# A change to a kernel

A Trainium2 kernel in raw Bass. Each change is traced through the code before it is run; then its result is given, and at the end why.

## The inputs

From the reference program:

~~~python
kernel_name = 'mk_conv_attn_hybrid_d2_conv_nhwc256_r4_64897f'
~~~

The reference program's inputs, by name, type and shape:

~~~text
x: float32 [8, 16, 16, 64]
L0_conv_dw_w: float32 [3, 3, 1, 64]
L0_conv_dw_b: float32 [64]
L0_conv_om_w: float32 [64, 216]
L0_conv_om_b: float32 [216]
L0_conv_vp_w: float32 [64, 64]
L0_conv_vp_b: float32 [64]
L0_conv_op_w: float32 [64, 64]
L1_attn_Wq: float32 [64, 64]
L1_attn_bq: float32 [64]
L1_attn_Wk: float32 [64, 64]
L1_attn_bk: float32 [64]
L1_attn_Wv: float32 [64, 64]
L1_attn_bv: float32 [64]
L1_ffn_gate_w: float32 [64, 16]
L1_ffn_gate_b: float32 [16]
L1_ffn_w1: float32 [16, 64, 128]
L1_ffn_w2: float32 [16, 64, 128]
L1_ffn_w3: float32 [16, 128, 64]
~~~

## The kernel

This version passes the check below. Parts that the changes do not touch are left out, as marked.

~~~python
from contextlib import ExitStack
import concourse.bass as bass
from concourse import mybir
F32 = mybir.dt.float32
F32R = mybir.dt.float32r
BF16 = mybir.dt.bfloat16
ALU = mybir.AluOpType
ACT = mybir.ActivationFunctionType
AX_X = mybir.AxisListType.X
P = 128
IMAGES, H, W, C = 8, 16, 16, 64
PIX = H * W
TT = IMAGES * PIX // P
TPI = PIX // P
# ... lines 15 to 18 left out
QUART = 4
DUO = 2
DUOS = GROUPS // DUO
QUARTETS = GROUPS // QUART
COLS = TAPS * PIX
BANK = 512
# ... lines 25 to 31 left out
EXPERTS, HIDDEN = 16, 128
SCALE = float(C) ** -0.5
GN_EPS, LN_EPS = 1e-5, 1e-5
def wait(eng, sem, value):
    if isinstance(value, int) and value <= 0:
        return
    eng.wait_ge(sem, value)
def count(eng, value):
    return value if isinstance(value, int) else eng.snap(value)
def spread(ap, dim, n):
    ap = ap.unsqueeze(dim)
    return ap.broadcast_to([n if k == dim else size for k, size in enumerate(ap.shape)])
KEEP = {"pair": P, "fold": QUARTETS * 32, "vp_w": C, "vp_bias": C, "rows": DUO, "op_w": C, "dw": TAPS, "dw_bias": 1}
# ... lines 45 to 52 left out
def conv_stage(nc, d, t_tok):
    with ExitStack() as ctx:
        def sb(name, shape, dt=F32, where=ctx):
            return where.enter_context(nc.sbuf_tensor(name, shape, dt))
        def sem(name):
            return ctx.enter_context(nc.semaphore(name))
        keep = sb("keep", [P, KEEP_COLS])
        at = dict(zip(KEEP, columns(KEEP)))
        pair = keep[:, at["pair"]]
        fold = keep[:, at["fold"]].rearrange("p (q c) -> p q c", q=QUARTETS)
        vp_f = keep[:, at["vp_w"]]
        vp_bias = keep[:, at["vp_bias"]]
        rows = keep[:, at["rows"]]
# ... lines 66 to 68 left out
        rep = sb("rep", [P, QUART, P], F32R)
# ... lines 70 to 111 left out
        rep_f = start[:, ahead["rep"]].rearrange("p (j c) -> p j c", j=QUART)
# ... lines 113 to 116 left out
        ps_a = [ctx.enter_context(nc.psum_tensor(f"ps_a{i}", [P, BANK], F32)) for i in range(2)]
        ps_d = ctx.enter_context(nc.psum_tensor("ps_d", [P, BANK], F32))
        ps_m = [ctx.enter_context(nc.psum_tensor(f"ps_m{i}", [P, BANK], F32)) for i in range(2)]
# ... lines 120 to 181 left out
        def _(sp):
            for half in range(2):
                n = slice(half * IMAGES // 2, (half + 1) * IMAGES // 2)
                sp.dma_start(x_turned[:, n, :, :],
                             d["x_turned"].rearrange("c (n y x) -> c n y x", y=H, x=W)[:, n, :, :])\
                  .then_inc(x_in[half], 16)
            sp.dma_start(keep[:, :], d["keep"]).then_inc(keep_in, 16)
            sp.dma_start(start[:, :], d["start"]).then_inc(start_in, 16)
            sp.dma_start(place_f[96:99, :], d["place"]).then_inc(place_in, 16)
            sp.dma_start(t_tok[:, :, :], xview).then_inc(tokens_in, 16)
            def fill(n, par):
                made = count(sp, PAIRS * (n + 1))
                free = [count(sp, CPI * (n - 1) + CPQ * (q + 1)) for q in range(QUARTETS)]
                wait(sp, b_low, made)
                for q in range(QUARTETS):
                    wait(sp, a_ready, free[q])
                    for part, src in enumerate((a_h, a_l)):
                        sp.dma_start(ma[q][64 * part:64 * part + 64, :, :].bitcast(F32),
                                     src[64 * q:64 * q + 64, :, :].bitcast(F32)).then_inc(ma_filled[q], 16)
                    for m in (2 * q, 2 * q + 1):
                        for r in range(4):
                            src = (b_h, b_l)[r % 2][par]
                            sp.dma_start(mb[m][32 * r:32 * r + 32, :, :].bitcast(F32),
# ... lines 205 to 207 left out
            with sp.Fori(1, IMAGES // 2) as it:
# ... lines 209 to 211 left out
        def _(pe):
            wait(pe, keep_in, 16)
            wait(pe, chan_stats, IMAGES)
            pe.matmul(ps_m[0][:, 0:IMAGES], pair, chan[:, :, 0], start=True, stop=True).then_inc(pair_sums, 1)
            wait(pe, gn_steps, 4)
            pe.matmul(ps_m[0][:, IMAGES:2 * IMAGES], pair, gvar[:, :], start=True, stop=True)\
              .then_inc(pair_sums, 1)
            def positions(k, kind, par, signal):
                for c, tap in enumerate(range(2 * k, min(2 * k + 2, TAPS))):
# ... lines 221 to 226 left out
                    mm = pe.matmul(out, place[0:99, j, :, :].rearrange("p g x -> p (g x)"), grid[0:99, :],
                                   start=False, stop=True)
                mm.then_inc(signal, 1)
# ... lines 230 to 246 left out
            def job_v(half, n):
# ... lines 248 to 254 left out
                for y in range(H // 2):
                    for w, first in ((vp_h, True), (vp_l, False)):
                        mm = pe.matmul(ps_m[half][:, y * C:(y + 1) * C],
                                       xrep[:, y, :, :].rearrange("p r x -> p (r x)"), w[:, :],
                                       start=first, stop=not first)
                mm.then_inc(v_ps, 1)
            def job_out(i, free_sem, free):
                wait(pe, d_copied, i + 1)
                wait(pe, free_sem, free)
                for t in range(TPI):
                    for h in range(2):
                        mm = pe.matmul(ps_m[1][:, t * C:(t + 1) * C],
                                       d_sb[:, h * PIX + t * P:h * PIX + (t + 1) * P], op_w,
                                       start=h == 0, stop=h == 1)
                mm.then_inc(out_ps, 1)
# ... lines 270 to 274 left out
            def sample_x(c, i):
# ... lines 276 to 282 left out
                for col, j, tap, n in segments(c):
                    out = ps_t[c % TRING][:, col:col + n * PIX]
                    mm = pe.matmul(out, vt[:, QUART * q + j, :, :].rearrange("p y c -> p (y c)"),
                                   mb[2 * q + j // DUO][:, tap:tap + n, :].rearrange("p t x -> p (t x)"),
                                   start=True, stop=True)
                mm.then_inc(t_ready, 1)
            def replicate_a(c, i):
# ... lines 290 to 293 left out
                for col, j, tap, n in segments(c):
                    mm = pe.matmul(ps_a[c % 2][:, col:col + n * PIX], rep[:, j, :],
                                   ma[q][:, tap:tap + n, :].rearrange("p t x -> p (t x)"),
                                   start=True, stop=True)
                mm.then_inc(a_ready, 1)
            def reduce_chunks(r, i, par):
# ... lines 300 to 302 left out
                for c in range(SUM * r, SUM * (r + 1)):
                    for col, j, tap, n in segments(c):
                        mm = pe.matmul(ps_d[32 * j:32 * j + 32, 0:n * PIX],
                                       fold[:, c // CPQ, :], product(c, par)[:, col:col + n * PIX],
                                       start=c < QUART, stop=c >= CPI - 2, skip_group_check=True)
                mm.then_inc(reduced, 1)
            def image(i, par, made):
                n, npar = i + 1, 1 - par
                first_image = isinstance(i, int) and i == 0
                for c in range(CPI):
# ... lines 313 to 315 left out
                    if made and k is not None:
# ... lines 317 to 347 left out
        def _(act):
            replicated = lambda t: spread(t[:, :, :].rearrange("p g j -> p j g"), 3, 16)
            wait(act, keep_in, 16)
            act.activation(vp_h[:, :], vp_f, ACT.Copy).then_inc(w_act, 1)
            wait(act, start_in, 16)
            act.activation(om_hf[:, :, :], om_f, ACT.Copy).then_inc(w_act, 1)
            act.activation(om_h[:, :, :, :], replicated(om_f), ACT.Copy).then_inc(w_act, 1)
            act.activation(grid[:, :], grid_f, ACT.Copy).then_inc(w_act, 1)
            wait(act, w_dve, 1)
            act.activation(om_l[:, :, :, :], replicated(om_lf), ACT.Copy).then_inc(w_act, 1)
# ... lines 358 to 365 left out
            act.activation(place[96:99, :, :, :].rearrange("p j g x -> p (j g x)"), place_f[96:99, :],
                           ACT.Copy).then_inc(place_done, 1)
            act.activation(rep[:, :, :], rep_f, ACT.Copy).then_inc(w_act, 1)
            def xd_split(n, par):
# ... lines 370 to 372 left out
                act.activation(xd[par][:, :], conv[:, :, :].rearrange("p y x -> p (y x)"), ACT.Copy)\
                   .then_inc(xd_high, 1)
            def x_split(n):
                wait(act, v_ps, 2 * n)
                act.activation(x_parts[:, :, :], inner(n), ACT.Copy).then_inc(x_high, 1)
            def x_rep(half, n, quarters=(0, 1)):
                wait(act, x_low, n + 1)
                wait(act, v_ps, 2 * n + half)
                for s in quarters:
                    y = 8 * half + 4 * s
                    act.activation(xrep[:, 4 * s:4 * s + 4, :, :],
                                   spread(x_parts[:, y:y + 4, :].bitcast(F32), 2, 8), ACT.Copy)\
# ... lines 385 to 401 left out
            def high_part_a(k, n, par):
                wait(act, a_full, PAIRS * n + k + 1)
                act.activation(a_h[:, pair_cols(k), :], a_l[:, pair_cols(k), :].bitcast(F32), ACT.Copy)\
                   .then_inc(a_high, 1)
            def high_part_b(k, n, par):
                wait(act, x_hat, PAIRS * n + k + 1)
                act.activation(b_h[par][:, pair_cols(k), :], b_l[par][:, pair_cols(k), :].bitcast(F32), ACT.Copy)\
                   .then_inc(b_high, 1)
            def v_split(half, n):
                wait(act, v_done, 2 * n + half + 1)
                wait(act, vt_ready, 4 * n)
                act.activation(v_parts[:, 8 * half:8 * half + 8, :, :].rearrange("p y g c -> p y (g c)"),
                               v_sb[:, :, :], ACT.Copy).then_inc(v_high, 1)
            def tables(q, n):
                wait(act, v_low, 2 * n + 2)
                wait(act, t_ready, CPI * (n - 1) + CPQ * (q + 1))
                for g in range(DUO):
                    groups = slice(QUART * q + g, QUART * (q + 1), DUO)
                    act.activation(vt[:, groups, :, :],
                                   v_parts[:, :, groups, :].bitcast(F32).rearrange("p y g c -> p g y c"),
                                   ACT.Copy, scale=rows[:, g:g + 1]).then_inc(vt_ready, 1)
            def copy_a(c, i):
                wait(act, a_ready, CPI * i + c + 1)
                wait(act, weighted, CPI * i + c - AREP + 1)
                act.activation(a_rep[c % AREP][:, :], ps_a[c % 2][:, :], ACT.Copy).then_inc(a_copied, 1)
            def copy_d(i):
                wait(act, reduced, SPI * (i + 1))
                wait(act, out_ps, i)
                act.activation(d_sb[:, :], ps_d[:, :], ACT.Copy).then_inc(d_copied, 1)
            def image(i, par, made, ahead):
                n, npar = i + 1, 1 - par
                for c in range(CPI):
# ... lines 434 to 451 left out
                    for half, quarter, at in ((0, 0, 13), (0, 1, 15), (1, 0, 21), (1, 1, 22)):
                        if made and c == at:
# ... lines 454 to 484 left out
        def _(dve):
# ... lines 486 to 496 left out
            dve.tensor_tensor(gdev[:, :], chan[:, :, 0], gmean[:, :], ALU.subtract).then_inc(gn_steps, 1)
            wait(dve, gn_steps, 2)
            dve.tensor_tensor(gsq[:, :], gdev[:, :], gdev[:, :], ALU.mult).then_inc(gn_steps, 1)
            wait(dve, gn_steps, 3)
            dve.tensor_tensor(gvar[:, :], gsq[:, :], chan[:, :, 1], ALU.add).then_inc(gn_steps, 1)
            wait(dve, pair_sums, 2)
            dve.tensor_scalar(gvar_eps[:, :], ps_m[0][:, IMAGES:2 * IMAGES], GN_EPS, None, ALU.add).then_inc(gn_steps, 1)
            wait(dve, w_act, 2)
            dve.tensor_tensor(om_lf[:, :, :], om_f, om_hf[:, :, :].bitcast(F32), ALU.subtract).then_inc(w_dve, 1)
            dve.tensor_tensor(vp_l[:, :], vp_f, vp_h[:, :].bitcast(F32), ALU.subtract).then_inc(w_dve, 1)
            wait(dve, start_in, 16)
            dve.tensor_copy(bias_s[:, 0, :, :], bias_f).then_inc(bias_steps, 1)
            for part in range(2):
                wait(dve, bias_steps, 2 * part + 1)
                dve.tensor_tensor(bias_f, bias_f, bias_s[:, part, :, :], ALU.subtract)\
# ... lines 512 to 519 left out
            dve.scalar_tensor_tensor(out=gshift[:, :], in0=gmean[:, :], scalar=-1.0, in1=grstd[:, :],
                                     op0=ALU.mult, op1=ALU.mult).then_inc(gn_steps, 1)
            wait(dve, bias_steps, 8)
            dve.tensor_copy(place[0:96, :, :, :],
                            spread(bias_sel[0:96, :, :].rearrange("p g j -> p j g"), 3, 16))\
               .then_inc(place_done, 1)
            def tap_step(tap, n):
# ... lines 527 to 532 left out
                if tap == 0:
                    dve.tensor_scalar(conv[:, :, :], src, dw[:, 0:1], dw_bias[:, 0:1],
                                      ALU.mult, ALU.add).then_inc(taps_done, 1)
                else:
                    dve.scalar_tensor_tensor(out=conv[:, :, :], in0=src, scalar=dw[:, tap:tap + 1],
                                             in1=conv[:, :, :], op0=ALU.mult, op1=ALU.add)\
                       .then_inc(taps_done, 1)
            def hat_y(k, n, par):
                wait(dve, y_abs, PAIRS * n + k + 1)
                v = a_l[:, pair_cols(k), :].bitcast(F32)
                dve.tensor_scalar(v, v, 1.0, 1.0, ALU.min, ALU.subtract).then_inc(y_hat, 1)
            def masked(k, n, par):
# ... lines 545 to 548 left out
                dve.tensor_tensor(v, ps_m[(3 * k + 1) % 2][:, 0:w], v, ALU.mult).then_inc(a_full, 1)
            def hat_x(k, n, par):
                wait(dve, x_abs, PAIRS * n + k + 1)
                v = b_l[par][:, pair_cols(k), :].bitcast(F32)
                dve.tensor_scalar(v, v, 1.0, 1.0, ALU.min, ALU.subtract).then_inc(x_hat, 1)
            def v_out(half, n):
                wait(dve, v_ps, 2 * n + half + 1)
                wait(dve, v_low, 2 * n + half)
                dve.tensor_tensor(v_sb[:, :, :], ps_m[half][:, :].rearrange("p (y c) -> p y c", c=C),
                                  spread(vp_bias, 1, 8), ALU.add).then_inc(v_done, 1)
            def weight(c, i, par):
# ... lines 560 to 562 left out
                dve.tensor_tensor(product(c, par)[:, :], ps_t[c % TRING][:, :], a_rep[c % AREP][:, :], ALU.mult)\
                   .then_inc(weighted, 1)
            def residual(i):
                wait(dve, out_ps, i + 1)
                t = t_tok[:, bass.ds(TPI * i, TPI), :].rearrange("p t c -> p (t c)")
                dve.tensor_tensor(t, ps_m[1][:, 0:TPI * C], t, ALU.add).then_inc(t_done, 1)
            def image(i, par, made, ahead):
                n, npar = i + 1, 1 - par
                for c in range(CPI):
                    weight(c, i, par)
                    k, kind = job_at(c)
                    if made and k is not None:
# ... lines 575 to 601 left out
        def _(pool):
# ... lines 603 to 607 left out
            def xd_low(n, par):
                wait(pool, v_low, 2 * n)
                wait(pool, xd_high, n + 1)
                pool.tensor_tensor(xd[par][64:P, :], conv[64:P, :, :].rearrange("p y x -> p (y x)"),
                                   xd[par][64:P, :].bitcast(F32), ALU.subtract).then_inc(xd_ready, 1)
            def low_parts(k, n, par):
# ... lines 614 to 616 left out
                for full, high, high_done, low_done in ((a_l, a_h, a_high, a_low),
                                                        (b_l[par], b_h[par], b_high, b_low)):
                    wait(pool, high_done, PAIRS * n + k + 1)
                    pool.tensor_tensor(full[:, pair_cols(k), :], full[:, pair_cols(k), :].bitcast(F32),
                                       high[:, pair_cols(k), :].bitcast(F32), ALU.subtract).then_inc(low_done, 1)
            def x_rest(n):
                wait(pool, xd_ready, min(n + 1, IMAGES) if isinstance(n, int) else n + 1)
                wait(pool, x_high, n + 1)
                pool.tensor_tensor(x_parts[64:P, :, :], inner(n)[64:P, :, :],
                                   x_parts[64:P, :, :].bitcast(F32), ALU.subtract).then_inc(x_low, 1)
            def v_rest(half, n):
# ... lines 628 to 632 left out
                pool.tensor_tensor(parts, v_sb[64:P, :, :], parts.bitcast(F32), ALU.subtract).then_inc(v_low, 1)
# ... lines 634 to 646 left out
            for k in range(PAIRS):
                low_parts(k, 0, 0)
            v_rest(0, 0)
            v_rest(1, 0)
            xd_low(1, 1)
            image(0, 0, True, True)
            image(1, 1, True, True)
            with pool.Fori(1, IMAGES // 2 - 1) as it:
                for par in range(2):
                    image(2 * it + par, par, True, True)
# ... lines 657 to 669 stand in the diff
            return ctx.enter_context(nc.sbuf_tensor(name, shape, dt))
        def ps(name):
            return ctx.enter_context(nc.psum_tensor(name, [P, BANK], F32))
        def sem(name):
            return ctx.enter_context(nc.semaphore(name))
        two = range(2)
        pack = sb("attention_pack", [P, ATTENTION_COLS])
        at = {n: pack[:, cols] for n, cols in zip(ATTENTION, columns(ATTENTION))}
        ident, q_bias, k_bias = at["ident"], at["q_bias"], at["k_bias"]
        SPLIT = ("q_w", "k_w", "v_w", "gate_w")
# ... lines 680 to 685 left out
        stats = [sb(f"ln_stats{s}", [P, TPI, 6]) for s in two]
        moments = [sb(f"ln_moments{s}", [P, TPI, 2]) for s in two]
        var_eps = [sb(f"ln_var{s}", [P, TPI]) for s in two]
        rstd = [sb(f"ln_rstd{s}", [P, TPI]) for s in two]
        normed = [sb(f"ln_out{s}", [P, TPI, 2, C]) for s in two]
        xs = [sb(f"xs{s}", [P, PIX], F32R) for s in two]
# ... lines 692 to 694 left out
        v_sb = sb("v_tok", [P, TPI, C])
# ... lines 696 to 699 left out
        rsum = sb("prob_rsum", [P, TPI])
        prob_t = sb("prob_t", [P, TPI, PIX])
        logit = sb("logit", [P, TPI, EXPERTS])
        ltop = sb("logit_max", [P, TPI])
        nltop = sb("logit_nmax", [P, TPI])
        gexp = sb("gexp", [P, TPI, EXPERTS + 6])
        grest = sb("grest", [P, TPI, EXPERTS + 6])
        top8 = sb("top8", [P, TPI, 8])
        top2 = sb("top2", [P, TPI, 8])
        gsel = sb("gsel", [P, TPI, EXPERTS])
# ... lines 710 to 739 stand in the diff
        piece_high = sem("piece_high")
        piece_low = sem("piece_low")
        ln_stat = [sem(f"ln_stat{s}") for s in two]
        ln_pow = [sem(f"ln_pow{s}") for s in two]
        ln_done = [sem(f"ln_done{s}") for s in two]
        x_ps = [sem(f"x_ps{s}") for s in two]
        x_high = [sem(f"x_high{s}") for s in two]
        x_low = [sem(f"x_low{s}") for s in two]
        qk_ps = sem("qk_ps")
        v_ps = sem("v_ps2")
# ... lines 750 to 759 left out
        rsum_done = sem("rsum_done")
        o_ps = sem("o_ps")
        res_done = sem("res_done")
        xf_done = sem("xf_done")
        g_ps = sem("g_ps")
        g_step = sem("g_step")
        g_exp = sem("g_exp")
        d_step = sem("d_step")
        h1_ps = sem("h1_ps")
        h2_ps = sem("h2_ps")
# ... lines 770 to 776 stand in the diff
        TOP_STEPS = 9
        out_view = out.rearrange("n h w c -> (n h w) c").rearrange("(t p) c -> p t c", p=P)
        def duet_at(r, slot):
            p = DUETS * (r - FIRST) + slot
            return p if 0 <= p < DUETS * IMAGES else None
        def adds(p):
            return p - (p + DUETS - 1) // DUETS
        def stages(r):
            return [n if 0 <= n < IMAGES else None for n in (r, r - 1, r - 2)]
        def piece_at(r, slot):
            places = [(a, b) for a in (1, 2) for b in (2, 3, 6, 7)]
            return places.index((r, slot)) if (r, slot) in places else None
        block = ctx.enter_context(nc.Block())
# ... lines 790 to 799 stand in the diff
        @block.vector
        def _(dve):
            def ln_stats(s, i):
                if s:
                    wait(dve, res_done, TPI * (i + 1))
                for t in range(TPI):
                    dve.bn_stats(stats[s][:, t, :], t_tok[:, TPI * i + t, :]).then_inc(ln_stat[s], 1)
                wait(dve, ln_stat[s], 5 * i + 2)
                for t in range(TPI):
                    dve.bn_aggr(moments[s][:, t, :], stats[s][:, t, :]).then_inc(ln_stat[s], 1)
                wait(dve, ln_stat[s], 5 * i + 4)
                dve.tensor_scalar(var_eps[s][:, :], moments[s][:, :, 1], LN_EPS, None, ALU.add)\
                   .then_inc(ln_stat[s], 1)
            def ln_apply(s, i):
                wait(dve, ln_pow[s], i + 1)
                wait(dve, x_ps[s], i)
                for t in range(TPI):
                    op = dve.tensor_scalar(normed[s][:, t, :, :], spread(t_tok[:, TPI * i + t, :], 1, 2),
                                           moments[s][:, t, 0:1], rstd[s][:, t:t + 1],
                                           ALU.subtract, ALU.mult)
                op.then_inc(ln_done[s], 1)
            def x_split(s, i):
                wait(dve, x_high[s], i + 1)
                dve.tensor_tensor(xs[s][64:P, :], ps_x[s][64:P, :], xs[s][64:P, :].bitcast(F32), ALU.subtract)\
                   .then_inc(x_low[s], 1)
            def qkv_low(i):
                wait(dve, k_high, i + 1)
                dve.scalar_tensor_tensor(out=q_s[64:P, :], in0=ps_qk[64:P, 0, :], scalar=q_bias[64:P, :],
                                         in1=q_s[64:P, :].bitcast(F32), op0=ALU.add, op1=ALU.subtract)\
                   .then_inc(q_low, 1)
                dve.scalar_tensor_tensor(out=k_l[:, :], in0=ps_qk[:, 1, :], scalar=k_bias,
                                         in1=k_h[:, :].bitcast(F32), op0=ALU.add, op1=ALU.subtract)\
# ... lines 832 to 834 left out
                dve.tensor_tensor(v_sb[:, :, :], ps_v, spread(at["v_bias"], 1, TPI), ALU.add).then_inc(v_done, 1)
            def score_max(i):
# ... lines 837 to 840 left out
                dve.tensor_scalar(ntop[:, :], top[:, :], -SCALE, None, ALU.mult).then_inc(max_step, 1)
            def add_values(i):
# ... lines 843 to 846 left out
                for t in range(TPI):
                    tok = t_tok[:, TPI * i + t, :]
                    dve.scalar_tensor_tensor(out=tok, in0=ps_o[:, t, :], scalar=rsum[:, t:t + 1], in1=tok,
                                             op0=ALU.mult, op1=ALU.add).then_inc(res_done, 1)
            def gate_logits(i):
                wait(dve, g_ps, i + 1)
                dve.tensor_tensor(logit[:, :, :], ps_logit.rearrange("p (t e) -> p t e", t=TPI),
                                  spread(at["gate_bias"], 1, TPI), ALU.add).then_inc(g_step, 1)
# ... lines 855 to 857 left out
                dve.tensor_scalar(nltop[:, :], ltop[:, :], -1.0, None, ALU.mult).then_inc(g_step, 1)
            def top_two(i):
                wait(dve, g_exp, TPI * (i + 1))
                base = TOP_STEPS * i
                for t in range(TPI):
                    dve.max(top8[:, t, :], gexp[:, t, 0:EXPERTS]).then_inc(d_step, 1)
                wait(dve, d_step, base + 2)
                dve.tensor_copy(top2[:, :, 0:2], top8[:, :, 0:2]).then_inc(d_step, 1)
                dve.tensor_tensor(tsum[:, :], top8[:, :, 0], top8[:, :, 1], ALU.add).then_inc(d_step, 1)
                wait(dve, d_step, base + 4)
                for t in range(TPI):
                    dve.match_replace(grest[:, t, :], top2[:, t, :], gexp[:, t, :], 0.0).then_inc(d_step, 1)
                dve.reciprocal(trec[:, :], tsum[:, :]).then_inc(d_step, 1)
                wait(dve, d_step, base + 7)
# ... lines 872 to 879 stand in the diff
                wait(dve, y_ps, u // 2 - 1)
# ... lines 881 to 924 stand in the diff
                        ln_stats(1, attend)
                    if slot == 6 and project is not None:
# ... lines 927 to 941 stand in the diff
                pool.tensor_tensor(rstd[s][:, :], var_eps[s][:, :], minus_half[:, :], ALU.pow)\
                    .then_inc(ln_pow[s], 1)
            def keep_x(i):
# ... lines 945 to 963 stand in the diff
                pool.tensor_tensor(w_l[w][:, e:e + PIECE, :], w_f[w][:, e:e + PIECE, :],
                                   w_h[w][:, e:e + PIECE, :].bitcast(F32), ALU.subtract).then_inc(piece_low, 1)
            for r in range(ROUNDS):
                project, attend, gate = stages(r)
                for slot in range(SLOTS):
# ... lines 969 to 975 stand in the diff
                    if slot == 5 and attend is not None:
                        power(1, attend)
                    if piece_at(r, slot) is not None:
                        low_piece(piece_at(r, slot))
            add(DUETS * IMAGES - 2)
            add(DUETS * IMAGES - 1)
        @block.scalar
        def _(act):
            wait(act, pack_in, 16)
            act.activation(pack_h[:, :], pack[:, 0:split_cols], ACT.Copy).then_inc(w_high, 1)
            def high(s, i):
                wait(act, x_ps[s], i + 1)
                if s:
                    wait(act, xf_done, i)
                    wait(act, g_ps, i)
                else:
                    wait(act, v_ps, i)
                act.activation(xs[s][:, :], ps_x[s][:, :], ACT.Copy).then_inc(x_high[s], 1)
# ... lines 994 to 1005 left out
            def copy_p(i):
                wait(act, p_ps, i + 1)
                wait(act, o_ps, i)
                act.activation(prob_t[:, :, :], ps_p, ACT.Copy).then_inc(p_done, 1)
            def gate_exp(i):
                wait(act, g_step, 3 * i + 3)
                wait(act, d_step, TOP_STEPS * i)
                for t in range(TPI):
                    act.activation(gexp[:, t, 0:EXPERTS], logit[:, t, :], ACT.Exp, bias=nltop[:, t:t + 1])\
                       .then_inc(g_exp, 1)
            def high_piece(k):
                w, e = k // 4, PIECE * (k % 4)
# ... lines 1018 to 1023 stand in the diff
                act.activation(gated[u % 2][:, :], ps_h1[u % 2][:, 0:PIX], ACT.Silu).then_inc(silu_done, 1)
            for r in range(ROUNDS):
# ... lines 1026 to 1039 stand in the diff
                    if slot == 4 and project is not None:
# ... lines 1041 to 1055 stand in the diff
                    mm = pe.transpose(ps_x[s][:, t * P:(t + 1) * P],
                                      normed[s][:, t, :, :].rearrange("p a c -> p (a c)"), ident)
                mm.then_inc(x_ps[s], 1)
            def project_qkv(i):
                wait(pe, x_low[0], i + 1)
                wait(pe, q_low, i)
                wait(pe, k_low, i)
                wait(pe, p_done, i)
                for c, n in enumerate(("q_w", "k_w")):
                    for w, first in ((wh[n], True), (wl[n], False)):
                        mm = pe.matmul(ps_qk[:, c, :], w, xs[0][:, :], start=first, stop=not first)
                mm.then_inc(qk_ps, 1)
                for t in range(TPI):
                    for w, first in ((wh["v_w"], True), (wl["v_w"], False)):
                        mm = pe.matmul(ps_v[:, t, :], xs[0][:, t * P:(t + 1) * P], w,
                                       start=first, stop=not first)
                mm.then_inc(v_ps, 1)
            def scores(i):
# ... lines 1074 to 1076 left out
                for t in range(TPI):
                    for k, first in ((k_h, True), (k_l, False)):
                        mm = pe.matmul(ps_s[:, t, :], q_s[:, t * P:(t + 1) * P], k[:, :],
                                       start=first, stop=not first)
                mm.then_inc(s_ps, 1)
            def turn_p(i):
                wait(pe, exp_done, TPI * (i + 1))
                for t in range(TPI):
                    for k in range(TPI):
                        mm = pe.transpose(ps_p[:, k, t * P:(t + 1) * P], prob[:, t, k * P:(k + 1) * P], ident)
                mm.then_inc(p_ps, 1)
            def values(i):
# ... lines 1089 to 1091 left out
                for t in range(TPI):
                    for k in range(TPI):
                        mm = pe.matmul(ps_o[:, t, :], prob_t[:, k, t * P:(t + 1) * P], v_sb[:, k, :],
                                       start=k == 0, stop=k == TPI - 1)
                mm.then_inc(o_ps, 1)
            def gate_product(i):
                wait(pe, x_low[1], i + 1)
                for t in range(TPI):
                    for w, first in ((wh["gate_w"], True), (wl["gate_w"], False)):
                        mm = pe.matmul(ps_logit[:, t * EXPERTS:(t + 1) * EXPERTS],
                                       xs[1][:, t * P:(t + 1) * P], w, start=first, stop=not first)
                mm.then_inc(g_ps, 1)
            def hidden_products(u):
                n, e = u // EXPERTS, u % EXPERTS
                tokens = xf[:, PIX * n:PIX * (n + 1)]
                if e == 0:
                    wait(pe, xf_done, n + 1)
                if n == 0 and e % PIECE == 0:
                    wait(pe, piece_low, 4 + e // PIECE + 1)
                wait(pe, silu_done, u - 1)
                for w, first in ((w_h[0], True), (w_l[0], False)):
                    mm = pe.matmul(ps_h1[u % 2][:, 0:PIX], w[:, e, :], tokens, start=first, stop=not first)
                mm.then_inc(h1_ps, 1)
                wait(pe, hidden_done, u - 1)
# ... lines 1116 to 1132 stand in the diff
                    p = duet_at(r, slot)
                    if p is not None:
                        hidden_products(2 * p)
# ... lines 1136 to 1156 stand in the diff
    for r in range(P):
        pair[r, r] = pair[r, r ^ 1] = 0.5
    fold = np.zeros((P, QUARTETS, 32), np.float32)
    for q in range(QUARTETS):
        for c in range(GC):
            fold[c::GC, q, GC * q + c] = 1.0
    rep = np.zeros((P, QUART, P), np.float32)
    for j in range(QUART):
        for y in range(16):
            rep[16 * j + y, j, GC * y:GC * y + GC] = rep[64 + 16 * j + y, j, GC * y:GC * y + GC] = 1.0
    rows = (np.arange(P)[:, None] // 16 % DUO == np.arange(DUO)).astype(np.float32)
    grid = np.zeros((P, H, W), np.float32)
    grid[[0, 32, 64, 96]] = 1.0
    grid[97] = np.arange(H)[:, None]
    grid[98] = np.arange(W)[None, :]
    place = np.zeros((3, OMJ, GROUPS, 16), np.float32)
    at = np.arange(16)
    for tap in range(TAPS):
        place[0, 2 * tap] = tap % 3 - 1 - at
# ... lines 1176 to 1182 stand in the diff
    rows = lambda v: np.ascontiguousarray(np.repeat(v.reshape(1, -1), P, 0))
    twice = lambda a: np.ascontiguousarray(np.concatenate([a, a], 0))
    op = f["L0_conv_op_w"].reshape(QUARTETS, QUART, GC, C)
    op_w = np.zeros((QUART, 32, C), op.dtype)
    for q in range(QUARTETS):
        op_w[:, GC * q:GC * q + GC] = op[q]
    om_b = np.zeros((P, GROUPS * OMJ), f["L0_conv_om_b"].dtype)
    om_b[[0, 32, 64]] = f["L0_conv_om_b"]
    four = lambda m: np.ascontiguousarray(np.tile(m, (2, 2)))
    return {
        "q_w": four(f["L1_attn_Wq"].T), "k_w": four(f["L1_attn_Wk"].T), "v_w": twice(f["L1_attn_Wv"].T),
        "q_bias": twice(f["L1_attn_bq"].reshape(C, 1)), "k_bias": twice(f["L1_attn_bk"].reshape(C, 1)),
        "v_bias": rows(f["L1_attn_bv"]), "gate_w": twice(f["L1_ffn_gate_w"]), "gate_bias": rows(f["L1_ffn_gate_b"]),
        "w1": twice(f["L1_ffn_w1"].transpose(1, 0, 2).reshape(C, -1)),
        "w2": twice(f["L1_ffn_w2"].transpose(1, 0, 2).reshape(C, -1)),
        "w3": np.ascontiguousarray(f["L1_ffn_w3"].transpose(1, 0, 2).reshape(HIDDEN, -1)),
        "x": f["x"], "x_turned": twice(f["x"].reshape(-1, C).T),
        "dw": twice(f["L0_conv_dw_w"].reshape(TAPS, C).T), "dw_bias": twice(f["L0_conv_dw_b"].reshape(C, 1)),
        "om_w": twice(f["L0_conv_om_w"]), "om_b": om_b, "vp_w": twice(f["L0_conv_vp_w"]),
        "vp_bias": rows(f["L0_conv_vp_b"]), "op_w": op_w.reshape(P, C),
    }
def packed(arrays, np):
    packs = {"keep": KEEP, "start": START, "attention": ATTENTION}
    members = {name for pack in packs.values() for name in pack}
    side = {p: np.ascontiguousarray(np.concatenate([arrays[n] for n in pack], 1)) for p, pack in packs.items()}
    return {**{n: a for n, a in arrays.items() if n not in members}, **side}
def program(nc, d, out, until=3):
    with ExitStack() as ctx:
        t_tok = ctx.enter_context(nc.sbuf_tensor("t_tok", [P, TT, C], F32))
        conv_stage(nc, d, t_tok)
        if until > 1:
            token_stage(nc, d, out, t_tok)
# ... lines 1215 to 1218 left out
        def _(sp):
            sp.dma_start(out.rearrange("n h w c -> (n h w) c").rearrange("(t p) c -> p t c", p=P),
                         t_tok[:, :, :]).then_inc(stored, 16)
            sp.wait_ge(stored, 16)
def kernel(**inputs):
    import numpy as np
    import concourse.bacc as bacc
    from concourse.bass_utils import run_bass_kernel_spmd
    arrays = packed({**laid_out(inputs, np), **shape_arrays(np)}, np)
    nc = bacc.Bacc("TRN2", target_bir_lowering=False, num_devices=1)
    d = {name: nc.dram_tensor(f"in_{name}", a.shape, mybir.dt.from_np(a.dtype), kind="ExternalInput").ap()
         for name, a in arrays.items()}
    out = nc.dram_tensor("out", (IMAGES, H, W, C), F32, kind="ExternalOutput").ap()
# ... lines 1232 to 1234 left out
~~~

## The check

Each version is built for the chip and then run in the instruction-level simulator with its race detector on. The run must end, and the outputs must be finite and agree with the reference within bounds. A version can fail by a data race, a semaphore race, a deadlock, NaN or inf, wrong values, a read of memory that it has not written, or a refusal by the build. The simulator fills memory that was never written with NaN and refuses most reads of bytes that still belong to an earlier tile.

## Change 1, to the kernel above

~~~diff
--- before.py
+++ after.py
@@ -657,13 +657,14 @@
             image(IMAGES - 2, 0, True, False)
             image(IMAGES - 1, 1, False, False)
 ATTENTION = {"q_w": P, "k_w": P, "v_w": C, "gate_w": EXPERTS, "ident": P, "q_bias": 1, "k_bias": 1,
-             "v_bias": C, "gate_bias": EXPERTS}
+             "v_bias": C, "gate_bias": EXPERTS, "join": C}
 ATTENTION_COLS = sum(ATTENTION.values())
 def token_stage(nc, d, out, t_tok):
     SLOTS = 8
     DUETS = EXPERTS // 2
     FIRST = 3
     ROUNDS = FIRST + IMAGES
+    FINISH = 4
     PIECE = EXPERTS // 4
     with ExitStack() as ctx:
         def sb(name, shape, dt=F32):
@@ -710,30 +711,37 @@
         tsum = sb("tsum", [P, TPI])
         trec = sb("trec", [P, TPI])
         xf = sb("xf", [P, IMAGES * PIX], F32R)
-        dispatch = sb("dispatch", [P, TT, EXPERTS])
+        spaced = sb("spaced", [P, TPI, P])
+        dispatch = sb("dispatch", [P, IMAGES * PIX], F32R)
+        select_f = sb("select_f", [P, DUETS, P])
+        select = sb("select", [P, DUETS, P], F32R)
         w_f = [sb(f"w{k}_f", [P, EXPERTS, HIDDEN]) for k in (1, 2)]
         w_h = [sb(f"w{k}_h", [P, EXPERTS, HIDDEN], F32R) for k in (1, 2)]
         w_l = [sb(f"w{k}_l", [P, EXPERTS, HIDDEN], F32R) for k in (1, 2)]
         w3 = sb("w3", [P, EXPERTS, C])
         gated = [sb(f"gated{b}", [P, PIX]) for b in two]
         hidden = [sb(f"hidden{b}", [P, PIX]) for b in range(4)]
-        share = [sb(f"share{b}", [P, 2, TPI, C]) for b in two]
-        total = [sb(f"total{b}", [P, 2, TPI, C]) for b in two]
+        factor = [sb(f"factor{b}", [P, PIX]) for b in two]
+        share = [sb(f"share{b}", [P, PIX]) for b in two]
+        total = [sb(f"total{b}", [P, PIX]) for b in two]
         ps_xv = ps("ps_xv")
         ps_x = [ps_xv[:, 0:PIX], None]
         ps_v = ps_xv[:, PIX:PIX + TPI * C].rearrange("p (t c) -> p t c", t=TPI)
         ps_qk = ps_s = ps_p = ps("ps_qk")[:, :].rearrange("p (w x) -> p w x", w=TPI)
         ps_oxg = ps("ps_oxg")
-        ps_x[1] = ps_oxg[:, 0:PIX]
+        ps_x[1] = ps_d = ps_oxg[:, 0:PIX]
         ps_o = ps_oxg[:, PIX:PIX + TPI * C].rearrange("p (t c) -> p t c", t=TPI)
         ps_logit = ps_oxg[:, PIX + TPI * C:PIX + TPI * (C + EXPERTS)]
         ps_h1 = [ps(f"ps_h1{b}") for b in two]
         ps_h2 = [ps(f"ps_h2{b}") for b in two]
-        ps_y = ps("ps_y")[:, :].rearrange("p (e t c) -> p e t c", e=4, t=TPI)[:, 0:2, :, :]
+        ps_yf = ps("ps_yf")
+        ps_y, ps_f, ps_z = ps_yf[:, 0:PIX], ps_yf[:, PIX:2 * PIX], ps_yf[:, 0:TPI * C]
         pack_in = sem("pack_in")
         w1_in = sem("w1_in")
         w2_in = sem("w2_in")
         w3_in = sem("w3_in")
+        select_in = sem("select_in")
+        select_done = sem("select_done")
         cleared = sem("cleared2")
         w_high = sem("w_high")
         w_low = sem("w_low")
@@ -770,7 +778,12 @@
         silu_done = sem("silu_done")
         hidden_done = sem("hidden_done")
         y_ps = sem("y_ps")
+        d_ps = sem("d_ps")
+        d_high = sem("d_high")
+        d_low = sem("d_low")
+        factor_done = sem("factor_done")
         weighed = sem("weighed")
+        z_ps = sem("z_ps")
         added = sem("added")
         finished = sem("finished")
         stored = sem("stored")
@@ -790,10 +803,11 @@
         @block.sync
         def _(sp):
             sp.dma_start(pack[:, :], d["attention"]).then_inc(pack_in, 16)
-            for w, name, arrived in ((w_f[0], "w1", w1_in), (w_f[1], "w2", w2_in), (w3, "w3", w3_in)):
-                sp.dma_start(w[:, :, :], d[name].rearrange("p (e h) -> p e h", e=EXPERTS)).then_inc(arrived, 16)
+            for w, name, arrived in ((w_f[0], "w1", w1_in), (w_f[1], "w2", w2_in), (w3, "w3", w3_in),
+                                     (select_f, "select", select_in)):
+                sp.dma_start(w[:, :, :], d[name].rearrange("p (e h) -> p e h", e=w.shape[1])).then_inc(arrived, 16)
             for n in range(0, IMAGES, 2):
-                wait(sp, finished, 2 * (n + 2))
+                wait(sp, finished, n + 2)
                 sp.dma_start(out_view[:, TPI * n:TPI * (n + 2), :],
                              t_tok[:, TPI * n:TPI * (n + 2), :]).then_inc(stored, 16)
             wait(sp, stored, 16 * IMAGES // 2)
@@ -872,8 +886,15 @@
                 dve.tensor_tensor(gsel[:, :, :], gexp[:, :, 0:EXPERTS], grest[:, :, 0:EXPERTS], ALU.subtract)\
                    .then_inc(d_step, 1)
                 wait(dve, d_step, base + 8)
-                dve.tensor_tensor(dispatch[:, TPI * i:TPI * (i + 1), :], gsel[:, :, :],
-                                  spread(trec[:, :], 2, EXPERTS), ALU.mult).then_inc(d_step, 1)
+                wait(dve, d_ps, i)
+                rows = spaced[:, :, 0:64].rearrange("p t (a e) -> p t a e", a=2)[:, :, :, 0:EXPERTS]
+                dve.tensor_tensor(rows, spread(gsel[:, :, :], 2, 2), spread(spread(trec[:, :], 2, 2), 3, EXPERTS),
+                                  ALU.mult).then_inc(d_step, 1)
+            def dispatch_low(i):
+                wait(dve, d_high, i + 1)
+                rows = dispatch[32:32 + EXPERTS, PIX * i:PIX * (i + 1)]
+                dve.tensor_tensor(rows, ps_d[32:32 + EXPERTS, :], rows.bitcast(F32), ALU.subtract)\
+                   .then_inc(d_low, 1)
             def hide(u):
                 wait(dve, silu_done, u + 1)
                 wait(dve, h2_ps, u + 1)
@@ -881,44 +902,49 @@
                 dve.tensor_tensor(hidden[u % 4][:, :], ps_h2[u % 2][:, 0:PIX], gated[u % 2][:, :], ALU.mult)\
                    .then_inc(hidden_done, 1)
             def weigh(p):
-                n, e = p // DUETS, 2 * (p % DUETS)
+                n = p // DUETS
                 wait(dve, y_ps, p + 1)
-                if e == 0:
-                    wait(dve, d_step, TOP_STEPS * (n + 1))
-                    wait(dve, finished, 2 * (n - 1))
+                wait(dve, factor_done, p + 1)
+                if p % DUETS == 0:
+                    wait(dve, z_ps, n - 1)
                     target = total[n % 2]
                 else:
                     wait(dve, added, adds(p - 1))
                     target = share[p % 2]
-                weights = dispatch[:, TPI * n:TPI * (n + 1), e:e + 2].rearrange("p t e -> p e t")
-                dve.tensor_tensor(target[:, :, :, :], ps_y, spread(weights, 3, C), ALU.mult).then_inc(weighed, 1)
+                dve.tensor_tensor(target[:, :], ps_y, factor[p % 2][:, :], ALU.mult).then_inc(weighed, 1)
+            def finish(n):
+                wait(dve, z_ps, n + 1)
+                tokens = t_tok[:, TPI * n:TPI * (n + 1), :].rearrange("p t c -> p (t c)")
+                dve.tensor_tensor(tokens, ps_z, tokens, ALU.add).then_inc(finished, 1)
             wait(dve, pack_in, 16)
             wait(dve, w_high, 1)
             dve.tensor_tensor(pack_l[:, :], pack[:, 0:split_cols], pack_h[:, :].bitcast(F32), ALU.subtract)\
                .then_inc(w_low, 1)
-            wait(dve, cleared, 4)
+            wait(dve, cleared, 5)
             for r in range(ROUNDS):
                 project, attend, gate = stages(r)
                 for slot in range(SLOTS):
                     p = duet_at(r, slot)
                     if p is not None:
+                        if slot == FINISH and p > DUETS:
+                            finish(p // DUETS - 1)
                         if p >= 2:
                             weigh(p - 2)
                         hide(2 * p)
                         hide(2 * p + 1)
-                    if slot == 0 and gate is not None:
+                    if slot == 1 and gate is not None:
                         x_split(1, gate)
                     if slot == 0 and project is not None:
                         ln_stats(0, project)
-                    if slot == 1 and attend is not None:
+                    if slot == 0 and attend is not None:
                         score_max(attend)
-                    if slot == 1 and gate is not None:
+                    if slot == 3 and gate is not None:
                         gate_logits(gate)
                     if slot == 2 and project is not None:
                         ln_apply(0, project)
                     if slot == 4 and project is not None:
                         x_split(0, project)
-                    if slot == 4 and gate is not None:
+                    if slot == 5 and gate is not None:
                         top_two(gate)
                     if slot == 5 and attend is not None:
                         add_values(attend)
@@ -927,15 +953,19 @@
                         qkv_low(project)
                     if slot == 7 and attend is not None:
                         ln_apply(1, attend)
+                    if slot == 7 and gate is not None:
+                        dispatch_low(gate)
             weigh(DUETS * IMAGES - 2)
             weigh(DUETS * IMAGES - 1)
+            finish(IMAGES - 1)
         @block.gpsimd
         def _(pool):
             pool.memset(minus_half[:, :], -0.5).then_inc(cleared, 1)
             pool.memset(gexp[:, :, EXPERTS:EXPERTS + 6], -1.0).then_inc(cleared, 1)
             pool.memset(top2[:, :, :], -1.0).then_inc(cleared, 1)
             pool.memset(grest[:, :, :], 0.0).then_inc(cleared, 1)
-            wait(pool, cleared, 4)
+            pool.memset(spaced[:, :, :], 0.0).then_inc(cleared, 1)
+            wait(pool, cleared, 5)
             def power(s, i):
                 wait(pool, ln_stat[s], 5 * (i + 1))
                 wait(pool, ln_done[s], i)
@@ -945,19 +975,11 @@
                 wait(pool, x_low[1], i + 1)
                 pool.tensor_copy(xf[:, PIX * i:PIX * (i + 1)], xs[1][:, :].bitcast(F32)).then_inc(xf_done, 1)
             def add(p):
-                n = p // DUETS
-                sums = total[n % 2]
-                wait(pool, weighed, p + 1)
                 if p % DUETS:
+                    sums = total[p // DUETS % 2]
+                    wait(pool, weighed, p + 1)
                     wait(pool, added, adds(p))
-                    pool.tensor_tensor(sums[:, :, :, :], sums[:, :, :, :], share[p % 2][:, :, :, :], ALU.add)\
-                        .then_inc(added, 1)
-                if p % DUETS == DUETS - 1:
-                    tokens = t_tok[:, TPI * n:TPI * (n + 1), :]
-                    wait(pool, added, adds(p + 1))
-                    for e in range(2):
-                        wait(pool, finished, 2 * n + e)
-                        pool.tensor_tensor(tokens, tokens, sums[:, e, :, :], ALU.add).then_inc(finished, 1)
+                    pool.tensor_tensor(sums[:, :], sums[:, :], share[p % 2][:, :], ALU.add).then_inc(added, 1)
             def low_piece(k):
                 w, e = k // 4, PIECE * (k % 4)
                 wait(pool, piece_high, k + 1)
@@ -969,7 +991,7 @@
                     p = duet_at(r, slot)
                     if p is not None and p >= 2:
                         add(p - 2)
-                    if slot == 0 and gate is not None:
+                    if slot == 1 and gate is not None:
                         keep_x(gate)
                     if slot == 0 and project is not None:
                         power(0, project)
@@ -1018,6 +1040,13 @@
                 wait(act, (w1_in, w2_in)[w], 16)
                 act.activation(w_h[w][:, e:e + PIECE, :], w_f[w][:, e:e + PIECE, :], ACT.Copy)\
                    .then_inc(piece_high, 1)
+            def dispatch_high(i):
+                wait(act, d_ps, i + 1)
+                act.activation(dispatch[:, PIX * i:PIX * (i + 1)], ps_d, ACT.Copy).then_inc(d_high, 1)
+            def copy_factor(p):
+                wait(act, y_ps, p + 1)
+                wait(act, weighed, p - 1)
+                act.activation(factor[p % 2][:, :], ps_f, ACT.Copy).then_inc(factor_done, 1)
             def silu(u):
                 wait(act, h1_ps, u + 1)
                 wait(act, hidden_done, u - 1)
@@ -1026,14 +1055,16 @@
                 project, attend, gate = stages(r)
                 for slot in range(SLOTS):
                     p = duet_at(r, slot)
-                    if slot == 0 and gate is not None:
-                        high(1, gate)
                     if p is not None:
+                        if p >= 2:
+                            copy_factor(p - 2)
                         silu(2 * p)
                         silu(2 * p + 1)
-                    if slot == 2 and attend is not None:
+                    if slot == 1 and attend is not None:
                         exps(attend)
-                    if slot == 2 and gate is not None:
+                    if slot == 1 and gate is not None:
+                        high(1, gate)
+                    if slot == 4 and gate is not None:
                         gate_exp(gate)
                     if slot == 3 and attend is not None:
                         copy_p(attend)
@@ -1041,15 +1072,24 @@
                         high(0, project)
                     if slot == 6 and project is not None:
                         qk_high(project)
+                    if slot == 7 and gate is not None:
+                        dispatch_high(gate)
                     if piece_at(r, slot) is not None:
                         high_piece(piece_at(r, slot))
+                    if (r, slot) == (0, 7):
+                        wait(act, select_in, 16)
+                        act.activation(select[:, :, :], select_f[:, :, :], ACT.Copy).then_inc(select_done, 1)
+            copy_factor(DUETS * IMAGES - 2)
+            copy_factor(DUETS * IMAGES - 1)
         @block.tensor
         def _(pe):
             wait(pe, pack_in, 16)
             wait(pe, w_low, 1)
-            wait(pe, cleared, 4)
+            wait(pe, cleared, 5)
             def turn(s, i):
                 wait(pe, ln_done[s], i + 1)
+                if s:
+                    wait(pe, d_low, i)
                 if s == 0:
                     wait(pe, v_done, i)
                 for t in range(TPI):
@@ -1116,17 +1156,35 @@
                 for w, first in ((w_h[1], True), (w_l[1], False)):
                     mm = pe.matmul(ps_h2[u % 2][:, 0:PIX], w[:, e, :], tokens, start=first, stop=not first)
                 mm.then_inc(h2_ps, 1)
+            def turn_dispatch(i):
+                wait(pe, d_step, TOP_STEPS * (i + 1))
+                wait(pe, res_done, TPI * min(i + 2, IMAGES))
+                for t in range(TPI):
+                    mm = pe.transpose(ps_d[:, t * P:(t + 1) * P], spaced[:, t, :], ident)
+                mm.then_inc(d_ps, 1)
             def output(p):
+                n = p // DUETS
                 if p == 0:
                     wait(pe, w3_in, 16)
+                    wait(pe, select_done, 1)
+                if p % DUETS == 0:
+                    wait(pe, d_low, n + 1)
+                wait(pe, weighed, p)
+                wait(pe, finished, (p - FINISH) // DUETS)
+                pe.matmul(ps_f, select[:, p % DUETS, :], dispatch[:, PIX * n:PIX * (n + 1)], start=True, stop=True)
                 wait(pe, hidden_done, 2 * (p + 1))
-                wait(pe, weighed, p)
                 for k in range(2):
                     u = 2 * p + k
-                    for t in range(TPI):
-                        mm = pe.matmul(ps_y[:, k, t, :], hidden[u % 4][:, t * P:(t + 1) * P],
-                                       w3[:, u % EXPERTS, :], start=True, stop=True)
+                    mm = pe.matmul(ps_y[64 * k:64 * k + 64, :], w3[:, u % EXPERTS, :], hidden[u % 4][:, :],
+                                   start=True, stop=True)
                 mm.then_inc(y_ps, 1)
+            def turn_sum(n):
+                wait(pe, added, adds(DUETS * (n + 1)))
+                wait(pe, weighed, min(DUETS * (n + 1) + FINISH - 1, DUETS * IMAGES))
+                for t in range(TPI):
+                    mm = pe.matmul(ps_z[:, t * C:(t + 1) * C], total[n % 2][:, t * P:(t + 1) * P], at["join"],
+                                   start=True, stop=True)
+                mm.then_inc(z_ps, 1)
             for r in range(ROUNDS):
                 project, attend, gate = stages(r)
                 for slot in range(SLOTS):
@@ -1136,21 +1194,26 @@
                         hidden_products(2 * p + 1)
                     if slot == 0 and attend is not None:
                         scores(attend)
-                    if slot == 0 and gate is not None:
+                    if slot == 3 and gate is not None:
                         gate_product(gate)
                     if slot == 3 and attend is not None:
                         turn_p(attend)
-                    if slot == 3 and project is not None:
+                    if slot == 4 and project is not None:
                         turn(0, project)
-                    if slot == 4 and attend is not None:
+                    if slot == 5 and attend is not None:
                         values(attend)
-                    if slot == 5 and project is not None:
+                    if slot == 6 and project is not None:
                         project_qkv(project)
-                    if slot == 7 and attend is not None:
-                        turn(1, attend)
+                    if slot == 7 and gate is not None:
+                        turn_dispatch(gate)
+                    if slot == 1 and gate is not None:
+                        turn(1, gate)
+                    if slot == FINISH and p is not None and p > DUETS:
+                        turn_sum(p // DUETS - 1)
                     if p is not None and p:
                         output(p - 1)
             output(DUETS * IMAGES - 1)
+            turn_sum(IMAGES - 1)
 def shape_arrays(np):
     ident = np.eye(P, dtype=np.float32)
     pair = np.zeros((P, P), np.float32)
@@ -1176,7 +1239,12 @@
         place[2, 2 * tap] = 1.0
         place[0, 2 * tap + 1] = tap // 3 - 1 - at
         place[1, 2 * tap + 1] = 1.0
-    return {"ident": ident, "pair": pair, "fold": fold.reshape(P, -1), "rows": rows, "rep": rep.reshape(P, -1),
+    select = np.zeros((P, EXPERTS // 2, 2, C), np.float32)
+    for e in range(EXPERTS):
+        select[[e, 32 + e], e // 2, e % 2] = 1.0
+    join = np.zeros((P, C), np.float32)
+    join[np.arange(P), np.arange(P) % C] = 1.0
+    return {"ident": ident, "select": select.reshape(P, -1), "join": join, "pair": pair, "fold": fold.reshape(P, -1), "rows": rows, "rep": rep.reshape(P, -1),
             "grid": grid.reshape(P, -1), "place": place.reshape(3, -1)}
 def laid_out(inputs, np):
     f = {k: np.asarray(v) for k, v in inputs.items()}
~~~

### Trace

1. Hunks in order.
 - `ATTENTION` gains `join`, and `FINISH = 4` is new.
 - `spaced`, `select_f`, `select` and `factor` are new. `dispatch`, `share` and `total` change shape. `ps_d` shares `ps_oxg`, and `ps_y`, `ps_f`, `ps_z` share bank `ps_yf`.
 - Semaphores `select_in`, `select_done`, `d_ps`, `d_high`, `d_low`, `factor_done` and `z_ps` are added.
 - Sync loads `select` and waits `finished` at n + 2.
 - Vector: `top_two` writes `spaced`. `dispatch_low`, a new `weigh` and `finish` appear, and slots move.
 - Pool: a fifth memset, `add` without the token sum, and `keep_x` in slot 1.
 - Scalar: `dispatch_high`, `copy_factor`, the `select` rounding, and slots move.
 - Tensor: `turn_dispatch`, new `output`, `turn_sum`, and slots move.
 - Host: `select` and `join` arrays.

2. Names and shapes. `join` is a [128, 64] array and a member of `ATTENTION`, so it is packed. It is appended after the earlier names, so the columns before it stay put. `select` is in no pack and reaches DRAM as [128, 1024]; `e=w.shape[1]` is 8, giving [128, 8, 128]. Both match.

3. PSUM space. The banks are `ps_xv`, `ps_qk`, `ps_oxg`, two `ps_h1`, two `ps_h2` and `ps_yf`: eight. Each `ps_yf` part is 256 fp32 or less, so 2 KiB holds them. SBUF grows by about 18 KiB; the total cannot be formed from the printed lines.

4. Is `spaced` defined before its transpose? Pool zeroes all of it, and vector and tensor both wait `cleared` 5; there are five memsets. `rows` is [P, 2, 2, 16] at columns 0..15 and 32..47. `gsel` spread at dim 2 and `trec` spread twice have the same shape. `top_two` counts 2+1+1+2+1+1+1 = 9 steps, which agrees with `TOP_STEPS`.

5. Dispatch chain for gate 0 (round 2, slot 7). `turn_dispatch(0)` waits `d_step` 9 and `res_done` 4. `add_values(1)` runs at slot 5 of the same round and brings `res_done` to 4, so both are met. `dispatch_high` follows `d_ps` 1 and writes all 128 partitions. `dispatch_low` follows `d_high` 1 and rewrites partitions 32..47, which start at a quadrant. `output(0)` waits `d_low` 1. For image 7, `min(9, 8)` gives 16, the final `res_done`. No stall arises here.

6. `ps_oxg` sharing. `turn(1, i)` waits `d_low` i, so the previous image's `ps_d` has been read. `turn_dispatch` waits for the residual adds. Whether `values` in slot 5 waits for `gate_logits` to have read `ps_logit` lies in left-out lines 1089 to 1091 and is not guessed at.

7. `select` values. Rows e and 32 + e hold ones in the columns of e's half. After the low rewrite, high plus low of expert e's weight is spread over 64 partitions. `ps_y` half k holds expert 2p + k, also on 64 partitions. The product therefore pairs correctly, and `join` sums the halves.

8. Ordinary turn of `ps_yf`. `output(p)` waits `weighed` p. `copy_factor(p)` waits `y_ps` p + 1, and `weigh(p)` waits both `y_ps` p + 1 and `factor_done` p + 1. The tensor write, scalar read and vector read thus follow one another. `copy_factor(p)` waits `weighed` p − 1 for its two-deep ring. For p = 0, 1, 2 all are reachable: at loop p = 2 vector runs `weigh(0)`, whose `output(0)` was issued at loop p = 1.

9. Now the finish point, by hand. `duet_at(4, 4)` is 8·1 + 4 = 12, the first time `slot == FINISH and p > DUETS` holds (round 3 slot 4 gives p = 4). The tensor queue there runs `hidden_products(24)`, `hidden_products(25)`, possibly `turn(0, 4)`, then `turn_sum(0)`, then `output(11)`.
 `turn_sum(0)` waits `added` at adds(8) = 8 − 15//8 = 7 and `weighed` at min(8 + 4 − 1, 64) = 11.

10. Where does `weighed` 11 come from? Each `weigh` increments once, and `weigh(p - 2)` is called at loop p. Through loop p = 11 that is `weigh(0)` to `weigh(9)`, a count of 10. The eleventh is `weigh(10)`, called at loop p = 12. The vector code at that loop is, in order:
 `if slot == FINISH and p > DUETS: finish(p // DUETS - 1)`
 `if p >= 2: weigh(p - 2)`
 So `finish(0)` comes first, and it opens with `wait(dve, z_ps, n + 1)`, that is `z_ps` 1.

11. Who raises `z_ps`? Only `turn_sum`, by `mm.then_inc(z_ps, 1)`. `turn_sum(0)` is the first call. It stands behind `wait(pe, weighed, 11)`, which needs `weigh(10)`, which stands behind `finish(0)` on the vector queue. Could another engine raise `weighed`? Its only increment is in `weigh`. Could `weigh(10)` pass the blocked wait? Raw code issues a queue in program order, and the Trainium skill's PSUM page calls the vector queue strict FIFO. The cycle is closed: vector waits for tensor and tensor waits for vector.

12. Does an off-by-one in the counts undo this? `output(10)` was issued at loop p = 11, so `weigh(10)` would have its data; only its queue place blocks it. The wait of 11 is also the one that frees `ps_y` from `output(10)`, so tensor does need that read. In the final calls `weigh(62)` and `weigh(63)` precede `finish(7)`, and `turn_sum(7)` waits min(67, 64) = 64, so the tail would complete. The in-loop case differs.

13. Remaining places. `output(11)` waits `finished` at 7//8 = 0 although `turn_sum(0)` precedes it. Its `weighed` 11 would follow `finish(0)` by vector queue order, so it closes. `weigh(16)` waits `z_ps` 1, and `target` is `total[0]`, guarded by that wait. Sync waits `finished` 2 for the first pair, which one increment per image would supply. None of these is reached in time to matter.

14. Weighing. Rounds 0 to 3 and slots 0 to 3 of round 4 show no fault in the printed lines. At round 4 slot 4 the vector engine should stop at `z_ps` 1 and the tensor engine at `weighed` 11, on every schedule. An unseen ordering on `ps_oxg` is only a possibility. The forecast is a deadlock.

Verdict before the run: it deadlocks (chance of passing: 3 in 100).

### Result

The version deadlocked.

~~~text
DeadlockException: Deadlock detected!
simulate(): machine quiescent with 40 timeline(s) still parked — deadlock:
  core 0 I-5921: parked on SemWait { wait: SyncWait { sync_type: semaphore, id: 209, ant_name: Some("finished"), wait_mode: sem_ge_imm, wait_value: Some(2), wait_reg: None }, receive_overhead_ns: 0 }
  core 0 I-6278: parked on SemWait { wait: SyncWait { sync_type: semaphore, id: 207, ant_name: Some("z_ps"), wait_mode: sem_ge_imm, wait_value: Some(1), wait_reg: None }, receive_overhead_ns: 7 }
  core 0 I-7318: parked on SemWait { wait: SyncWait { sync_type: semaphore, id: 206, ant_name: Some("weighed"), wait_mode: sem_ge_imm, wait_value: Some(11), wait_reg: None }, receive_overhead_ns: 8 }
  core 0 I-7708: parked on SemWait { wait: SyncWait { sync_type: semaphore, id: 201, ant_name: Some("y_ps"), wait_mode: sem_ge_imm, wait_value: Some(12), wait_reg: None }, receive_overhead_ns: 4 }
  core 0 I-8669: parked on SemWait { wait: SyncWait { sync_type: semaphore, id: 206, ant_name: Some("weighed"), wait_mode: sem_ge_imm, wait_value: Some(11), wait_reg: None }, receive_overhead_ns: 29 }
[cut]
~~~

## Trying a fix

Steps 10 and 11 found it: the message's `z_ps` 1 is `finish(0)`, ahead of `weigh(10)`, and `weighed` 11 matches `turn_sum(0)`. `weigh` must come first. Step 13's cover for `output(11)` then ends, so that call must wait for `finished` 1.

~~~diff
--- before.py
+++ after.py
@@ -927,8 +927,8 @@
                     p = duet_at(r, slot)
                     if p is not None:
+                        if p >= 2:
+                            weigh(p - 2)
                         if slot == FINISH and p > DUETS:
                             finish(p // DUETS - 1)
-                        if p >= 2:
-                            weigh(p - 2)
                         hide(2 * p)
                         hide(2 * p + 1)
@@ -1171,5 +1171,5 @@
                     wait(pe, d_low, n + 1)
                 wait(pe, weighed, p)
-                wait(pe, finished, (p - FINISH) // DUETS)
+                wait(pe, finished, (p - FINISH + 1) // DUETS)
                 pe.matmul(ps_f, select[:, p % DUETS, :], dispatch[:, PIX * n:PIX * (n + 1)], start=True, stop=True)
                 wait(pe, hidden_done, 2 * (p + 1))
~~~

`weigh(10)` now brings `weighed` to 11, `turn_sum(0)` raises `z_ps`, and `finish(0)` reads `ps_z` before `output(11)` overwrites it, since (11 - 4 + 1) // 8 is 1. `output(19)` and `output(59)` wait for 2 and 7, which `finish(1)` and `finish(6)` supply. The hidden products ahead of `turn_sum` need only earlier hides. The remaining risk is a race on `ps_oxg` in left-out waits, or wrong values in the later rounds that the deadlock hid; passing is likely. Chance of passing: 86 in 100.

The patched version passed the check.

The run confirms both edits together: `turn_sum(0)` gets its eleventh `weigh`, and `output(11)` follows the read of `ps_z`. It was not run on a chip, and neither hunk was run alone. This cures the fault and keeps the change; it gives up only `finish` ahead of `weigh`. The forecast's "need only earlier hides" is false: `hidden_products` also has `wait(pe, silu_done, u - 1)`, which earlier `silu` calls meet.

## Why change 1 failed

The deciding rule comes from the code: a wait blocks all later work on its queue, and here two queues wait for each other. The Trainium skill's PSUM page calls VectorE's queue strict FIFO, so a chip would hang too (not run). Before the change Pool added the sums to `t_tok`, so the vector queue had no `z_ps` wait, and `ps_y` had a bank without `ps_z`.

The trace in hindsight. The forecast was right. Steps 10 and 11 decided it, by the count of `weigh` calls before p = 12 and the place of `finish(0)` ahead of the next. Step 13's closure, "would follow `finish(0)` by vector queue order", held only for the failing order; the repair drops that order, and the second hunk replaces it with a wait. Step 13's "None of these is reached in time to matter" is wrong for sync: it had reached its wait for `finished` 2, where the message shows it parked behind the cycle. Step 6 left open a wait on `ps_oxg` that lies in left-out lines; the patched version's clean run leaves no reported fault there. Step 3's SBUF total was not formed, and the build accepted it.

To carry over. When a change adds a wait between two in-order queues, find the call that completes the awaited count and follow the waits ahead of that call. None of them may need a call that stands behind the new wait. If the two calls are then swapped, recheck every overwrite that relied on their old order.
